# Threshold that chooses between the factored attention path and the general softmax path

A Trainium2 kernel in raw Bass, reviewed for correctness before it was run.

## The reference

~~~python
import numpy as np
import jax
import jax.numpy as jnp
def _softmax(x, axis=-1):
    return jax.nn.softmax(x, axis=axis)
def _gelu(x):
    return jax.nn.gelu(x, approximate=True)
def _silu(x):
    return jax.nn.silu(x)
def _sigmoid(x):
    return jax.nn.sigmoid(x)
def _layernorm(x, axis=-1, eps=1e-05):
    m = jnp.mean(x, axis=axis, keepdims=True)
    v = jnp.var(x, axis=axis, keepdims=True)
    return (x - m) / jnp.sqrt(v + eps)
def _scatter_add(tgt, idx, src, axis=0):
    return tgt.at[idx].add(src)
def _segment_sum(src, seg, n):
    return jax.ops.segment_sum(src, seg, n)
kernel_name = 'mk_adj_preln_d1_adj_r2_326f29'
def setup_inputs(seed: int=0):
    np.random.seed(seed)
    _w = jnp.asarray
    def _rec_inputs():
        import jax
        import jax.numpy as jnp
        _gk = jax.random.key(seed)
        x = -0.0006058 + 1.001 * jax.random.normal(jax.random.fold_in(_gk, 1), (4096, 128), jnp.float32)
        _w = (1.0 + jnp.arange(4096, dtype=jnp.float32)) ** (-0.5)
        _w = _w / _w.mean()
        _pij = jnp.clip(0.00390625 * _w[:, None] * _w[None, :], 0.0, 1.0)
        _a = jax.random.uniform(jax.random.fold_in(_gk, 2), (4096, 4096)) < _pij
        adj = _a.astype(jnp.int32)
        return (x, adj)
    x, adj = _rec_inputs()
    def _L0_gnn_setup():
        import jax, jax.numpy as jnp
        import numpy as np
        N, F = (4000, 128)
        NEG_SLOPE = 0.2
        key = jax.random.key(seed)
        k1, k2, k3, k4, k5, k6, k7 = jax.random.split(key, 7)
        node_embeddings = jax.random.normal(k1, (N, F), dtype=jnp.float32)
        adj_matrix = jax.random.randint(k2, (N, N), 0, 2, dtype=jnp.int32)
        s = 1.0 / np.sqrt(F)
        W_w = jax.random.uniform(k3, (F, F), dtype=jnp.float32, minval=-s, maxval=s)
        W_b = jax.random.uniform(k4, (F,), dtype=jnp.float32, minval=-s, maxval=s)
        s2 = 1.0 / np.sqrt(2 * F)
        a_src = jax.random.uniform(k5, (F,), dtype=jnp.float32, minval=-s2, maxval=s2)
        a_dst = jax.random.uniform(k6, (F,), dtype=jnp.float32, minval=-s2, maxval=s2)
        a_b = jax.random.uniform(k7, (), dtype=jnp.float32, minval=-s2, maxval=s2)
        return {'node_embeddings': node_embeddings, 'adj_matrix': adj_matrix, 'W_w': W_w, 'W_b': W_b, 'a_src': a_src, 'a_dst': a_dst, 'a_b': a_b}
    _L0_gnn_all = _L0_gnn_setup()
    _L0_gnn_in = {k: v for k, v in _L0_gnn_all.items() if k in ('W_w', 'W_b', 'a_src', 'a_dst', 'a_b')}
    del _L0_gnn_all
    return {'x': x, 'adj': adj, 'L0_gnn_W_w': _L0_gnn_in['W_w'], 'L0_gnn_W_b': _L0_gnn_in['W_b'], 'L0_gnn_a_src': _L0_gnn_in['a_src'], 'L0_gnn_a_dst': _L0_gnn_in['a_dst'], 'L0_gnn_a_b': _L0_gnn_in['a_b']}
def reference(x, adj, L0_gnn_W_w, L0_gnn_W_b, L0_gnn_a_src, L0_gnn_a_dst, L0_gnn_a_b):
    import jax
    import jax.numpy as jnp
    def _L0_gnn_ref(node_embeddings, adj_matrix, W_w, W_b, a_src, a_dst, a_b):
        import jax, jax.numpy as jnp
        import numpy as np
        N, F = (4000, 128)
        NEG_SLOPE = 0.2
        H = node_embeddings @ W_w.T + W_b
        e = (H @ a_src)[:, None] + (H @ a_dst)[None, :] + a_b
        e = jnp.where(adj_matrix == 0, -jnp.inf, e)
        e = jnp.where(e >= 0, e, NEG_SLOPE * e)
        attn = jax.nn.softmax(e, axis=1)
        return attn @ H
    h = jnp.maximum(_layernorm(x, axis=-1), 0.0)
    x = x + _L0_gnn_ref(h, adj, L0_gnn_W_w, L0_gnn_W_b, L0_gnn_a_src, L0_gnn_a_dst, L0_gnn_a_b)
    return x
_drawn_inputs = setup_inputs
def setup_inputs(seed=0):
    import zlib
    import numpy as np
    out = dict(_drawn_inputs(seed))
    spreads = {}
    factors = {'L0_gnn_a_src': 8.0, 'L0_gnn_a_dst': 5.812}
    for name, (base, spread) in spreads.items():
        noise = np.random.default_rng([zlib.crc32(name.encode()), seed]).standard_normal(out[name].shape)
        drawn = base * np.exp(spread * noise) if base else spread * noise
        out[name] = jnp.asarray(drawn.astype(out[name].dtype))
    for name, factor in factors.items():
        out[name] = (out[name] * factor).astype(out[name].dtype)
    return out
~~~

## The kernel before

This version passed the check below.

~~~python
from contextlib import ExitStack
import concourse.bass as bass
from concourse import mybir
def graph_attention_kernel(nc, x, adj, W_w, W_b, a_src, a_dst, a_b, constants, out):
    f32, f16, f8 = mybir.dt.float32, mybir.dt.float16, mybir.dt.float8e4
    i32, u32 = mybir.dt.int32, mybir.dt.uint32
    ALU = mybir.AluOpType
    ACT = mybir.ActivationFunctionType
    AX = mybir.AxisListType
    N, F = x.shape
    P = 128
    Q, C, B, K = 4, 8, 32, 4
    TILES = N // P
    H_GROUPS = -(-TILES // 3)
    EPS, SLOPE = 1e-5, 0.2
    ONE = 2.0 ** 14
    H_NORM = float(F) ** 0.5 * 1.001
    MASKED = -3e38
    RING = 4
    LEAD = RING - 1
    AHEAD = 16 + 2 * RING - 1
    SPREAD = 10.0
    ACT_SIGNS = (1, 2)
    PAD = F + 1
    S, T_ = PAD, PAD + 1
    GLOB = 5
    HG = 3
    EDGE = 0x38383838
    x_v = x.rearrange("(q c b k) f -> q b c (k f)", q=Q, c=C, b=B, k=K)
    adj_q = adj.rearrange("(s c a k) (q j) -> c k s q a j", s=Q, c=C, a=B, k=K, q=Q)
    adj_rows = adj.rearrange("(q c b k) j -> c k q b j", q=Q, c=C, b=B, k=K)
    out_rows = out.rearrange("(q c b k) f -> c k q b f", q=Q, c=C, b=B, k=K)
    ctx = ExitStack()
    with ctx:
        def sb(name, shape, dt=f32):
            return ctx.enter_context(nc.sbuf_tensor(name, shape, dt))
        def sem(name):
            return ctx.enter_context(nc.semaphore(name))
        x_sb = sb("x_sb", [P, TILES, F])
        xn = sb("xn", [P, TILES, F])
        AT = sb("AT", [P, 2, C, 512], u32)
        hT = AT[:, 1].bitcast(f32).rearrange("p c i -> p (c i)")
        raw = sb("raw", [P, RING, 2, 1024], i32)
        adj8 = sb("adj8", [P, RING, 2048], f8)
        lo_mask = sb("lo_mask", [P, RING, 512], u32)
        hi_mask = sb("hi_mask", [P, RING, 512], u32)
        BD = sb("BD", [P, TILES, 2, 2, PAD], f16)
        nt_col = sb("nt_col", [P, TILES])
        BD_col = sb("BD_col", [P, 2, TILES])
        AC_col = sb("AC_col", [P, 2, TILES])
        red = sb("red", [P, 3])
        top3 = sb("top3", [3, 1])
        glob_w = sb("glob_w", [3, GLOB])
        glob = sb("glob", [P, GLOB])
        ga = sb("ga", [P, 4, 2 * PAD])
        acc = sb("acc", [P, 4, 2 * PAD])
        tot = sb("tot", [P, 4, PAD + 1])
        attn = sb("attn", [P, 4, F])
        res = sb("res", [P, 4, F])
        H = sb("H", [P, TILES, F + 3])
        s_col, t_col = H[:, :, S], H[:, :, T_]
        prod = xn[:].rearrange("p t f -> p (t f)")[:, 0:3 * 2 * K * PAD].rearrange(
            "p (r x k f) -> p r x k f", r=3, x=2, k=K)
        W_sb = sb("W_sb", [F, F])
        Ws = sb("Ws", [F, F])
        w_aug = sb("w_aug", [F, F + 2])
        consts = sb("consts", [P, P + 8])
        ident = consts[:, 0:P]
        ones = sb("ones", [P, P])
        diag_b = sb("diag_b", [P, P])
        diag_e = sb("diag_e", [P, P])
        bias_row = sb("bias_row", [P, F + 2])
        e_bc = sb("e_bc", [P, F])
        w_src_bc = sb("w_src_bc", [F, P])
        w_dst_bc = diag_b
        bias_bc = sb("bias_bc", [F, P])
        b_col = sb("b_col", [F, 1])
        a_cols = sb("a_cols", [F, 2])
        ab_bc = sb("ab_bc", [P, 1])
        vec = sb("vec", [P, 16])
        stats = sb("stats", [P, TILES, 6])
        mean = sb("mean", [P, TILES])
        var = sb("var", [P, TILES])
        rstd = sb("rstd", [P, TILES])
        tmp = sb("tmp", [P, TILES])
        s_bc = sb("s_bc", [P, N])
        flag = sb("flag", [P, 4], i32)
        t_bc = s_bc
        g_adj = raw[:, 0:2].rearrange("p r s j -> p (r s j)")
        g_pen = AT[:, 0].bitcast(f32).rearrange("p c i -> p (c i)")
        g_e = xn.rearrange("p t f -> p (t f)")
        g_pt = lo_mask[:, 0:2].bitcast(f32).rearrange("p r (k i) -> p r k i", k=K)
        g_max = sb("g_max", [P, 2])
        g_den = sb("g_den", [P, 1])
        g_out = res[:, 0]
        ps = ctx.enter_context(nc.psum_tensor("ps", [P, 8, 512], f32))
        small_in = sem("small_in")
        x_in = [sem(f"x_in{i}") for i in range(4)]
        ssq_ready = sem("ssq_ready")
        scaled_ready = sem("scaled_ready")
        weights_in_psum = sem("weights_in_psum")
        weights_ready = sem("weights_ready")
        var_ready = sem("var_ready")
        std_ready = sem("std_ready")
        xn_ready = sem("xn_ready")
        xnT_in_psum = sem("xnT_in_psum")
        hT_ready = sem("hT_ready")
        H_in_psum = sem("H_in_psum")
        H_ready = sem("H_ready")
        w_dst_ready = sem("w_dst_ready")
        tbc_in_psum = sem("tbc_in_psum")
        tbc_ready = sem("tbc_ready")
        dve_order = sem("dve_order")
        act_gate = sem("act_gate")
        pe_gate = sem("pe_gate")
        sbc_in_psum = sem("sbc_in_psum")
        sbc_ready = sem("sbc_ready")
        red_ready = sem("red_ready")
        red_in_psum = sem("red_in_psum")
        glob_w_ready = sem("glob_w_ready")
        glob_in_psum = sem("glob_in_psum")
        glob_ready = sem("glob_ready")
        flag_ready = sem("flag_ready")
        BD_ready = sem("BD_ready")
        AC_logs = sem("AC_logs")
        AC_ready = sem("AC_ready")
        prod_ready = sem("prod_ready")
        tables_ready = sem("tables_ready")
        tables_hi_ready = sem("tables_hi_ready")
        raw_in = [sem(f"raw_in{i}") for i in range(RING)]
        raw_converted = sem("raw_converted")
        halves_turned = sem("halves_turned")
        act_signs = sem("act_signs")
        dve_signs = sem("dve_signs")
        lo_masks = sem("lo_masks")
        masks_ready = sem("masks_ready")
        steps_used = sem("steps_used")
        group_done = sem("group_done")
        ga_ready = sem("ga_ready")
        banks_free = sem("banks_free")
        sums_read = sem("sums_read")
        divisors_ready = sem("divisors_ready")
        attn_ready = sem("attn_ready")
        res_ready = sem("res_ready")
        res_stored = [sem(f"res_stored{i}") for i in range(4)]
        g_adj_in = sem("g_adj_in")
        g_adj_free = sem("g_adj_free")
        g_e_ready = sem("g_e_ready")
        g_p_ready = sem("g_p_ready")
        g_pT_in_psum = sem("g_pT_in_psum")
        g_pT_ready = sem("g_pT_ready")
        g_pt_used = sem("g_pt_used")
        g_out_ready = sem("g_out_ready")
        g_out_stored = sem("g_out_stored")
        block = ctx.enter_context(nc.Block())
        @block.sync
        def _(sp):
            for i in range(4):
                for c in (2 * i, 2 * i + 1):
                    sp.dma_start(x_sb[:, K * c:K * c + K, :].rearrange("p k f -> p (k f)"),
                                 x_v[:, :, c, :]).then_inc(x_in[i], 16)
            def load(h, c, k, pair):
                for i in range(2):
                    sp.dma_start(raw[:, h % RING, i, :], adj_q[c, k, 2 * pair + i]).then_inc(raw_in[h % RING], 16)
            for h in range(8 + RING):
                if h >= RING:
                    sp.wait_ge(raw_converted, h - RING + 1)
                load(h, h // 8, h % 8 // 2, h % 2)
            sp.wait_ge(flag_ready, 1)
            fast = sp.value_load(flag[0:1, 0:1], min_val=0, max_val=1)
            with sp.If(fast == 1):
                for i in range(K):
                    sp.sem_inc(res_stored[i], 16)
                def store(m):
                    for k in range(K):
                        sp.wait_ge(res_ready, 4 * m + (k + 5))
                        sp.dma_start(out_rows[m, k], res[:, k, :]).then_inc(res_stored[k], 16)
                def loads(m, r0, r1):
                    for r in range(r0, r1):
                        sp.wait_ge(raw_converted, 8 * m + (r - RING + 1))
                        load(r, m + r // 8, r % 8 // 2, r % 2)
                loads(0, 8 + RING, AHEAD)
                with sp.Fori(0, C - 3) as m:
                    store(m)
                    loads(m, AHEAD, AHEAD + 8)
                store(C - 3)
                loads(C - 3, AHEAD, 24)
                store(C - 2)
                store(C - 1)
                for i in range(K):
                    sp.wait_ge(res_stored[i], 16 + 16 * C)
            with sp.Else():
                for i in range(RING):
                    sp.wait_ge(raw_in[i], 32 * 3)
                sp.sem_inc(g_out_stored, 16)
                with sp.Fori(0, C) as c:
                    for k in range(K):
                        t = c * K + k
                        sp.wait_ge(g_adj_free, t + 1)
                        sp.dma_start(g_adj[:], adj_rows[c, k]).then_inc(g_adj_in, 16)
                        sp.wait_ge(g_out_ready, t + 2)
                        sp.dma_start(out_rows[c, k], g_out).then_inc(g_out_stored, 16)
                sp.wait_ge(g_out_stored, 16 * TILES + 16)
        @block.scalar
        def _(act):
            act.dma_start(W_sb[:], W_w[:, :]).then_inc(small_in, 16)
            act.dma_start(consts[:], constants[:, :]).then_inc(small_in, 16)
            act.dma_start(b_col[:], W_b.rearrange("(f o) -> f o", o=1)).then_inc(small_in, 16)
            act.dma_start(a_cols[:, 0:1], a_src.rearrange("(f o) -> f o", o=1)).then_inc(small_in, 16)
            act.dma_start(a_cols[:, 1:2], a_dst.rearrange("(f o) -> f o", o=1)).then_inc(small_in, 16)
            act.dma_start(ab_bc[:], a_b[0:1, 0:1].partition_broadcast(P)).then_inc(small_in, 16)
            act.wait_ge(small_in, 96)
            nc.scalar.activation(Ws[:], W_sb[:], ACT.Square, accum_out=vec[:, 0:1]).then_inc(ssq_ready, 1)
            act.wait_ge(ssq_ready, 1)
            nc.scalar.activation(vec[:, 1:2], vec[:, 0:1], ACT.Sqrt).then_inc(ssq_ready, 1)
            def convert(h, at):
                act.wait_ge(raw_in[at % RING], (h // RING if isinstance(h, int) else h) * 32 + 32)
                if at >= RING:
                    act.wait_ge(halves_turned, at - RING + 1)
                nc.scalar.activation(adj8[:, at % RING, :], raw[:, at % RING].rearrange("p s j -> p (s j)"),
                                     ACT.Sign, saturate=False).then_inc(raw_converted, 1)
            convert(0, 0)
            act.wait_ge(var_ready, 1)
            nc.scalar.activation(rstd[:], var[:], ACT.Sqrt).then_inc(std_ready, 1)
            nc.scalar.activation(vec[:, 7:8], vec[:, 0:1], ACT.Exp, scale=0.0)
            def spread_s(g):
                act.wait_ge(sbc_in_psum, g + 1)
                nc.scalar.activation(s_bc[:, 512 * g:512 * g + 512], ps[:, 5 + g % 2, :], ACT.Identity,
                                     bias=bias_row[:, F:F + 1]).then_inc(sbc_ready, 1)
            act.wait_ge(weights_ready, 2)
            for g in range(8):
                act.wait_ge(xnT_in_psum, g + 1)
                nc.scalar.activation(hT[:, 512 * g:512 * g + 512], ps[:, g % 2, :], ACT.Relu).then_inc(hT_ready, 1)
                if g >= 1:
                    spread_s(g - 1)
                if g < 7:
                    convert(g + 1, g + 1)
            spread_s(7)
            act.wait_ge(glob_ready, 1)
            nc.scalar.activation(BD_col[:, 0], t_col, ACT.Exp, bias=glob[:, 0:1])
            nc.scalar.activation(BD_col[:, 1], t_col, ACT.Exp, bias=glob[:, 1:2], scale=SLOPE).then_inc(BD_ready, 1)
            act.wait_ge(AC_logs, 1)
            nc.scalar.activation(AC_col[:], AC_col[:], ACT.Exp).then_inc(AC_ready, 1)
            act.wait_ge(flag_ready, 1)
            fast = act.value_load(flag[0:1, 0:1], min_val=0, max_val=1)
            with act.If(fast == 1):
                def tables_hi(c):
                    act.wait_ge(prod_ready, c + 1)
                    nc.scalar.activation(BD[:, K * c:K * c + K, :, 0, :],
                                         prod[:, c % 3].rearrange("p x k f -> p k x f"),
                                         ACT.Copy).then_inc(tables_hi_ready, 1)
                def step(m, r, build=False, turn=True):
                    c, ss = r % 8, m + r // 8
                    if build:
                        tables_hi(c)
                    if turn:
                        act.wait_ge(raw_in[r % RING], m * 64 + (32 * (r // RING) + 96))
                        act.wait_ge(halves_turned, 8 * m + (r + 5))
                        act.sem_inc(act_gate, 1)
                        nc.scalar.activation(adj8[:, r % RING, :], raw[:, r % RING].rearrange("p s j -> p (s j)"),
                                             ACT.Sign, saturate=False).then_inc(raw_converted, 1)
                    act.wait_ge(steps_used, 8 * m + (r + 1))
                    act.sem_inc(act_gate, 1)
                    signs = lo_mask[:, r % RING].bitcast(mybir.dt.int8).rearrange("p (i k) -> p k i", k=K)
                    for k in range(ACT_SIGNS[c % 2]):
                        last = nc.scalar.activation(signs[:, k], s_bc[:, bass.ds(ss * 512, 512)], ACT.Sign,
                                                    bias=H[:, K * c + k, T_:T_ + 1])
                    last.then_inc(act_signs, 1)
                def evict(m):
                    for k in range(K):
                        if k < K - 1:
                            act.wait_ge(group_done, 3 * m + (k + 1))
                        else:
                            act.wait_ge(steps_used, 8 * m + (8 + RING))
                        if k == 0:
                            act.wait_ge(sums_read, m + 1)
                        act.sem_inc(act_gate, 1)
                        nc.scalar.activation(ga[:, k, :], ps[:, k, 0:2 * PAD], ACT.Copy,
                                             scale=AC_col[:, 0, bass.ds(4 * m + k, 1)]).then_inc(ga_ready, 1)
                act.wait_ge(AC_ready, 1)
                act.wait_ge(sbc_ready, 8)
                for r in range(LEAD):
                    step(0, r, build=True)
                for r in range(LEAD, LEAD + 8):
                    step(0, r, build=r < 8)
                evict(0)
                with act.Fori(1, C - 2) as m:
                    for r in range(LEAD, LEAD + 8):
                        step(m, r)
                    evict(m)
                for r in range(LEAD, LEAD + 8):
                    step(C - 2, r, turn=r < 8)
                evict(C - 2)
                for r in range(LEAD, 8):
                    step(C - 1, r, turn=False)
                evict(C - 1)
            with act.Else():
                for g in range(8):
                    act.wait_ge(tbc_in_psum, g + 1)
                    nc.scalar.activation(t_bc[:, 512 * g:512 * g + 512], ps[:, 4 + g % 2, :], ACT.Identity,
                                         bias=bias_row[:, F + 1:F + 2]).then_inc(tbc_ready, 1)
                with act.Fori(0, TILES) as t:
                    act.wait_ge(g_e_ready, t + 1)
                    nc.scalar.activation(g_e[:, :], g_e[:, :], ACT.Exp, bias=g_max[:, 1:2]).then_inc(g_p_ready, 1)
                    for g in range(8):
                        act.wait_ge(g_pT_in_psum, t * 8 + g + 1)
                        if g >= 2:
                            act.wait_ge(g_pt_used, t * 8 + (g + 7))
                        nc.scalar.copy(g_pt[:, g % 2], ps[:, g % 2, :].rearrange("p (a b) -> p a b", a=4)
                                       ).then_inc(g_pT_ready, 1)
        @block.vector
        def _(dve):
            order = [0]
            def link(ins):
                order[0] += 1
                ins.then_inc(dve_order, 1)
                dve.wait_ge(dve_order, order[0])
            V = nc.vector
            at_v = AT[:].rearrange("p x c (k q a) -> p x k q c a", k=K, q=Q)
            def turn(parity, r):
                for i in range(2):
                    last = V.transpose(at_v[:, parity, r // 2, 2 * (r % 2) + i],
                                       adj8[:, r % RING, 1024 * i:1024 * i + 1024].bitcast(u32)
                                       .rearrange("p (c b) -> p c b", c=C))
                last.then_inc(halves_turned, 1)
            V.memset(ones[:], 1.0)
            V.memset(red[:], 0.0)
            V.memset(H[:, :, 0:1], ONE)
            def statistics(i):
                dve.wait_ge(x_in[i], 32)
                for t in range(8 * i, 8 * i + 8):
                    last = V.bn_stats(stats[:, t, :], x_sb[:, t, :])
                return last
            statistics(0)
            dve.wait_ge(small_in, 96)
            link(V.scalar_tensor_tensor(out=vec[:, 2:3], in0=b_col[:], scalar=-1.0, in1=b_col[:],
                                        op0=ALU.mult, op1=ALU.max))
            dve.wait_ge(ssq_ready, 2)
            link(V.scalar_tensor_tensor(out=vec[:, 3:4], in0=vec[:, 1:2], scalar=H_NORM, in1=vec[:, 2:3],
                                        op0=ALU.mult, op1=ALU.add))
            link(V.tensor_scalar(red[:, 2:3], vec[:, 3:4], 1e-15, 1e37, ALU.max, ALU.min))
            link(V.tensor_scalar(vec[:, 4:5].bitcast(i32), red[:, 2:3].bitcast(i32), 0x7F800000, None,
                                 ALU.bitwise_and))
            link(V.reciprocal(vec[:, 5:6], vec[:, 4:5]))
            link(V.tensor_scalar(vec[:, 5:6], vec[:, 5:6], ONE, None, ALU.mult))
            link(V.tensor_scalar(vec[:, 6:7], b_col[:], vec[:, 5:6], None, ALU.mult))
            V.tensor_scalar(Ws[:], W_sb[:], vec[:, 5:6], None, ALU.mult)
            V.tensor_scalar(diag_b[:], ident, vec[:, 6:7], None, ALU.mult)
            V.tensor_scalar(diag_e[:], ident, vec[:, 4:5], None, ALU.mult)
            V.tensor_scalar(bias_bc[:], ones[:], b_col[:], None, ALU.mult).then_inc(scaled_ready, 1)
            statistics(1)
            statistics(2)
            dve.wait_ge(weights_in_psum, 1)
            V.tensor_copy(w_aug[:], ps[:, 7, 0:F + 2]).then_inc(weights_ready, 1)
            V.tensor_copy(e_bc[:], ps[:, 7, 2 * F + 4:3 * F + 4])
            link(V.tensor_copy(bias_row[:], ps[:, 7, F + 2:2 * F + 4]))
            V.tensor_scalar(bias_row[:, F:F + 1], bias_row[:, F:F + 1], ab_bc[:], None, ALU.add)
            dve.wait_ge(weights_ready, 1)
            V.tensor_scalar(w_src_bc[:], ones[:], w_aug[:, F:F + 1], None, ALU.mult).then_inc(weights_ready, 1)
            link(statistics(3))
            V.tensor_tensor(var[:], stats[:, :, 2], stats[:, :, 5], ALU.add)
            V.tensor_tensor(mean[:], stats[:, :, 1], stats[:, :, 4], ALU.add)
            link(V.tensor_tensor(tmp[:], stats[:, :, 1], stats[:, :, 4], ALU.subtract))
            V.tensor_tensor(tmp[:], tmp[:], tmp[:], ALU.mult)
            V.tensor_scalar(mean[:], mean[:], 0.5, None, ALU.mult)
            link(V.tensor_scalar(var[:], var[:], 1.0 / F, EPS, ALU.mult, ALU.add))
            V.scalar_tensor_tensor(out=var[:], in0=tmp[:], scalar=0.25, in1=var[:],
                                   op0=ALU.mult, op1=ALU.add).then_inc(var_ready, 1)
            dve.wait_ge(std_ready, 1)
            link(V.reciprocal(rstd[:], rstd[:]))
            link(V.tensor_tensor(tmp[:], rstd[:], rstd[:], ALU.mult))
            link(V.tensor_tensor(tmp[:], tmp[:], var[:], ALU.mult))
            link(V.tensor_scalar(tmp[:], tmp[:], -0.5, 1.5, ALU.mult, ALU.add))
            link(V.tensor_tensor(rstd[:], rstd[:], tmp[:], ALU.mult))
            def take_H(i):
                dve.wait_ge(H_in_psum, i + 1)
                n = min(HG, TILES - HG * i)
                V.tensor_tensor(H[:, HG * i:HG * i + n, 1:F + 3],
                                ps[:, 2 + i % 3, 0:n * (F + 2)].rearrange("p (a f) -> p a f", a=n),
                                bias_row[:].unsqueeze(1).to_broadcast([P, n, F + 2]), ALU.add).then_inc(H_ready, 1)
            taken = 0
            for g in range(10):
                if g < 8:
                    for t in range(4 * g, 4 * g + 4):
                        last = V.tensor_scalar(xn[:, t, :], x_sb[:, t, :], mean[:, t:t + 1], rstd[:, t:t + 1],
                                               ALU.subtract, ALU.mult)
                    last.then_inc(xn_ready, 1)
                while taken < H_GROUPS and (min(HG * taken + HG, TILES) <= 4 * (g - 1) or g == 9):
                    take_H(taken)
                    taken += 1
                if 1 <= g < 9:
                    dve.wait_ge(raw_converted, g)
                    turn(0, g - 1)
            dve.wait_ge(H_ready, H_GROUPS)
            V.tensor_reduce(red[:, 0:1], t_col, AX.X, ALU.max)
            link(V.tensor_scalar(nt_col[:], t_col, -1.0, None, ALU.mult))
            V.tensor_reduce(red[:, 1:2], nt_col[:], AX.X, ALU.max).then_inc(red_ready, 1)
            dve.wait_ge(red_in_psum, 1)
            link(V.tensor_reduce(top3[:], ps[0:3, 7, 0:P], AX.X, ALU.max))
            V.tensor_scalar(glob_w[:], consts[0:3, P:P + GLOB], top3[:], None, ALU.mult).then_inc(glob_w_ready, 1)
            dve.wait_ge(glob_in_psum, 1)
            V.tensor_copy(glob[:], ps[:, 7, 0:GLOB]).then_inc(glob_ready, 1)
            dve.wait_ge(glob_ready, 1)
            V.tensor_scalar(tmp[:], s_col, 0.8, glob[:, 4:5], ALU.mult, ALU.add)
            link(V.tensor_scalar(vec[:, 8:9], glob[:, 3:4], 1e15, None, ALU.is_le))
            V.tensor_scalar(AC_col[:, 0], tmp[:], 0.0, None, ALU.min)
            V.tensor_scalar(AC_col[:, 1], tmp[:], -1.0, 0.0, ALU.mult, ALU.min).then_inc(AC_logs, 1)
            V.scalar_tensor_tensor(out=flag[:, 0:1], in0=glob[:, 2:3], scalar=SPREAD, in1=vec[:, 8:9],
                                   op0=ALU.is_le, op1=ALU.mult).then_inc(flag_ready, 1)
            dve.wait_ge(flag_ready, 1)
            fast = dve.value_load(flag[0:1, 0:1], min_val=0, max_val=1)
            with dve.If(fast == 1):
                dve.sem_inc(banks_free, 4)
                dve.sem_inc(sums_read, 1)
                def tables_lo(c):
                    dve.wait_ge(tables_hi_ready, c + 1)
                    V.tensor_tensor(BD[:, K * c:K * c + K, :, 1, :], prod[:, c % 3].rearrange("p x k f -> p k x f"),
                                    BD[:, K * c:K * c + K, :, 0, :], ALU.subtract).then_inc(tables_ready, 1)
                def step(m, parity, r, build=False, turned=True):
                    c, ss = r % 8, m + r // 8
                    dve.wait_ge(steps_used, 8 * m + (r + 1))
                    signs = lo_mask[:, r % RING].bitcast(mybir.dt.uint8).rearrange("p (i k) -> p k i", k=K)
                    for k in range(ACT_SIGNS[c % 2], K):
                        last = V.tensor_scalar(signs[:, k], s_bc[:, bass.ds(ss * 512, 512)],
                                               nt_col[:, K * c + k:K * c + k + 1], float(EDGE & 255), ALU.is_lt, ALU.mult)
                    last.then_inc(dve_signs, 1)
                    if turned:
                        if r == 8:
                            dve.wait_ge(masks_ready, 8 * m + 8)
                        dve.wait_ge(raw_converted, 8 * m + (r + 9))
                        turn((parity + r // 8 + 1) % 2, r % 8)
                    if build:
                        tables_lo(c)
                    dve.wait_ge(dve_signs, 8 * m + (r + 1))
                    dve.wait_ge(act_signs, 8 * m + (r + 1))
                    if c == 0:
                        dve.wait_ge(halves_turned, 8 * ss + 8)
                    adjT = AT[:, (parity + r // 8) % 2, c, :]
                    V.scalar_tensor_tensor(out=lo_mask[:, r % RING], in0=adjT, scalar=EDGE, in1=lo_mask[:, r % RING],
                                           op0=ALU.bitwise_and, op1=ALU.bitwise_and).then_inc(lo_masks, 1)
                    dve.wait_ge(lo_masks, 8 * m + (r + 1))
                    V.scalar_tensor_tensor(out=hi_mask[:, r % RING], in0=adjT, scalar=EDGE, in1=lo_mask[:, r % RING],
                                           op0=ALU.bitwise_and, op1=ALU.bitwise_xor).then_inc(masks_ready, 1)
                def evict(m):
                    for k in range(K):
                        dve.wait_ge(ga_ready, 4 * m + (k + 1))
                        V.scalar_tensor_tensor(out=acc[:, k, :], in0=ps[:, 4 + k, 0:2 * PAD],
                                               scalar=AC_col[:, 1, bass.ds(4 * m + k, 1)], in1=ga[:, k, :],
                                               op0=ALU.mult, op1=ALU.add).then_inc(banks_free, 1)
                def divide(m):
                    dve.wait_ge(banks_free, 4 * m + 8)
                    V.tensor_tensor(tot[:, :, 0:PAD], acc[:, :, 0:PAD], acc[:, :, PAD:2 * PAD],
                                    ALU.add).then_inc(sums_read, 1)
                    dve.wait_ge(sums_read, m + 2)
                    V.reciprocal(tot[:, :, PAD], tot[:, :, 0]).then_inc(divisors_ready, 1)
                    dve.wait_ge(divisors_ready, m + 1)
                    dve.wait_ge(res_ready, 4 * m + 4)
                    for k in range(K):
                        V.scalar_tensor_tensor(out=attn[:, k, :], in0=tot[:, k, 1:PAD],
                                               scalar=tot[:, k, PAD:PAD + 1], in1=e_bc[:],
                                               op0=ALU.mult, op1=ALU.mult).then_inc(attn_ready, 1)
                dve.wait_ge(sbc_ready, 8)
                dve.wait_ge(AC_ready, 1)
                for r in range(LEAD):
                    step(0, 0, r, build=True)
                for r in range(LEAD, LEAD + 8):
                    step(0, 0, r, build=r < 8)
                evict(0)
                divide(0)
                with dve.Fori(0, (C - 4) // 2) as pair:
                    for odd in (1, 0):
                        m = 2 * pair + (2 - odd)
                        for r in range(LEAD, LEAD + 8):
                            step(m, odd, r)
                        evict(m)
                        divide(m)
                for m in (C - 3, C - 2):
                    for r in range(LEAD, LEAD + 8):
                        step(m, m % 2, r, turned=m < C - 2 or r < 8)
                    evict(m)
                    divide(m)
                for r in range(LEAD, 8):
                    step(C - 1, 1, r, turned=False)
                evict(C - 1)
                divide(C - 1)
            with dve.Else():
                dve.wait_ge(halves_turned, 8)
                V.tensor_scalar(w_dst_bc[:], ones[:], w_aug[:, F + 1:F + 2], None, ALU.mult).then_inc(w_dst_ready, 1)
                dve.wait_ge(tbc_ready, 8)
                pen_v = g_pen[:].rearrange("p (c k q b) -> p q c b k", c=C, k=K, q=Q)
                adj_v = g_adj[:].rearrange("p (q c b k) -> p q c b k", q=Q, c=C, b=B)
                base = order[0]
                LINKS = 6
                dve.sem_inc(g_adj_free, 1)
                dve.sem_inc(g_out_ready, 1)
                with dve.Fori(0, TILES) as t:
                    step = [0]
                    def glink(ins):
                        step[0] += 1
                        ins.then_inc(dve_order, 1)
                        dve.wait_ge(dve_order, t * LINKS + (base + step[0]))
                    dve.wait_ge(g_adj_in, t * 16 + 16)
                    for q in range(Q):
                        last = V.tensor_scalar(pen_v[:, q], adj_v[:, q], 0.0, MASKED, ALU.is_equal, ALU.mult)
                    last.then_inc(g_adj_free, 1)
                    dve.wait_ge(g_pt_used, t * 8 + 8)
                    glink(V.tensor_scalar(g_e[:, :], t_bc[:], H[:, bass.ds(t, 1), S], None, ALU.add))
                    glink(V.scalar_tensor_tensor(out=g_e[:, :], in0=g_e[:, :], scalar=SLOPE, in1=g_e[:, :],
                                                 op0=ALU.mult, op1=ALU.max))
                    glink(V.tensor_tensor(g_e[:, :], g_e[:, :], g_pen[:], ALU.add))
                    glink(V.tensor_reduce(g_max[:, 0:1], g_e[:, :], AX.X, ALU.max))
                    V.tensor_scalar(g_max[:, 1:2], g_max[:, 0:1], -1e38, -1.0, ALU.max, ALU.mult).then_inc(g_e_ready, 1)
                    dve.wait_ge(g_pt_used, t * 8 + 16)
                    glink(V.reciprocal(g_den[:], ps[:, 2, 0:1]))
                    dve.wait_ge(g_out_stored, t * 16 + 16)
                    glink(V.scalar_tensor_tensor(out=g_out, in0=ps[:, 2, 1:PAD], scalar=g_den[:], in1=e_bc[:],
                                                 op0=ALU.mult, op1=ALU.mult))
                    V.tensor_tensor(g_out, g_out, x_sb[:, bass.ds(t, 1), :].rearrange("p o f -> p (o f)"),
                                    ALU.add).then_inc(g_out_ready, 1)
        @block.gpsimd
        def _(pool):
            pool.wait_ge(flag_ready, 1)
            pool.wait_ge(BD_ready, 1)
            fast = pool.value_load(flag[0:1, 0:1], min_val=0, max_val=1)
            with pool.If(fast == 1):
                pool.sem_inc(res_ready, 4)
                for c in range(C):
                    if c >= 3:
                        pool.wait_ge(tables_ready, c - 2)
                    for part in range(2):
                        last = nc.gpsimd.tensor_tensor(
                            prod[:, c % 3, part], H[:, K * c:K * c + K, 0:PAD],
                            BD_col[:, part, K * c:K * c + K].unsqueeze(2).to_broadcast([P, K, PAD]), ALU.mult)
                    last.then_inc(prod_ready, 1)
                with pool.Fori(0, C) as m:
                    for k in range(K):
                        pool.wait_ge(attn_ready, 4 * m + (k + 1))
                        pool.wait_ge(res_stored[k], m * 16 + 16)
                        nc.gpsimd.tensor_tensor(res[:, k, :], attn[:, k, :],
                                                x_sb[:, bass.ds(4 * m + k, 1), :].rearrange("p o f -> p (o f)"),
                                                ALU.add).then_inc(res_ready, 1)
        @block.tensor
        def _(pe):
            T = nc.tensor
            pe.wait_ge(small_in, 96)
            pe.wait_ge(scaled_ready, 1)
            T.transpose(ps[:, 7, 0:F], Ws[:], ident)
            T.matmul(ps[:, 7, F:F + 2], W_sb[:], a_cols[:], start=True, stop=True)
            T.matmul(ps[:, 7, F + 2:2 * F + 2], ones[:], diag_b[:], start=True, stop=True)
            T.matmul(ps[:, 7, 2 * F + 2:2 * F + 4], bias_bc[:], a_cols[:], start=True, stop=True)
            T.matmul(ps[:, 7, 2 * F + 4:3 * F + 4], ones[:], diag_e[:], start=True,
                     stop=True).then_inc(weights_in_psum, 1)
            for g in range(9):
                if g < 8:
                    pe.wait_ge(xn_ready, g + 1)
                    if g >= 2:
                        pe.wait_ge(hT_ready, g - 1)
                    for a in range(4):
                        last = T.transpose(ps[:, g % 2, P * a:P * a + P], xn[:, 4 * g + a, :], ident)
                    last.then_inc(xnT_in_psum, 1)
                if g >= 1:
                    if g == 1:
                        pe.wait_ge(weights_ready, 2)
                    pe.wait_ge(hT_ready, g)
                    if g >= 3:
                        pe.wait_ge(sbc_ready, g - 2)
                    T.matmul(ps[:, 5 + (g - 1) % 2, :], w_src_bc[:], hT[:, 512 * g - 512:512 * g],
                             start=True, stop=True).then_inc(sbc_in_psum, 1)
                    for t in range(4 * g - 4, 4 * g):
                        i, a = t // HG, t % HG
                        if a == 0 and i >= 3:
                            pe.wait_ge(H_ready, i - 2)
                        last = T.matmul(ps[:, 2 + i % 3, a * (F + 2):(a + 1) * (F + 2)], hT[:, P * t:P * t + P],
                                        w_aug[:], start=True, stop=True)
                        if a == HG - 1 or t == TILES - 1:
                            last.then_inc(H_in_psum, 1)
            pe.wait_ge(red_ready, 1)
            T.transpose(ps[0:3, 7, 0:P], red[:], ident).then_inc(red_in_psum, 1)
            pe.wait_ge(glob_w_ready, 1)
            T.matmul(ps[:, 7, 0:GLOB], ones[0:3, :], glob_w[:], start=True, stop=True).then_inc(glob_in_psum, 1)
            pe.wait_ge(flag_ready, 1)
            fast = pe.value_load(flag[0:1, 0:1], min_val=0, max_val=1)
            with pe.If(fast == 1):
                pe.wait_ge(sbc_ready, 8)
                pe.sem_inc(steps_used, RING)
                tables = BD[:].rearrange("p t x y f -> p t x (y f)")
                with pe.Fori(0, C) as ss:
                    for c in range(C):
                        pe.wait_ge(masks_ready, 8 * ss + (c + 1))
                        pe.sem_inc(pe_gate, 1)
                        los = lo_mask[:, c % RING].bitcast(f8).rearrange("p (i k) -> p k i", k=K)
                        his = hi_mask[:, c % RING].bitcast(f8).rearrange("p (i k) -> p k i", k=K)
                        for g in range(K):
                            if c == 0:
                                pe.wait_ge(banks_free, 4 * ss + (g + 1))
                                pe.sem_inc(pe_gate, 1)
                            for k in range(K):
                                first, final = c == 0 and k == 0, c == C - 1 and k == K - 1
                                T.matmul(ps[:, g, 0:2 * PAD], his[:, k, P * g:P * g + P], tables[:, K * c + k, 0],
                                         start=first, stop=final)
                                last = T.matmul(ps[:, 4 + g, 0:2 * PAD], los[:, k, P * g:P * g + P],
                                                tables[:, K * c + k, 1], start=first, stop=final)
                            if c == C - 1 and g < K - 1:
                                last.then_inc(group_done, 1)
                        last.then_inc(steps_used, 1)
            with pe.Else():
                pe.wait_ge(w_dst_ready, 1)
                for g in range(8):
                    if g >= 2:
                        pe.wait_ge(tbc_ready, g - 1)
                    T.matmul(ps[:, 4 + g % 2, :], w_dst_bc[:], hT[:, 512 * g:512 * g + 512],
                             start=True, stop=True).then_inc(tbc_in_psum, 1)
                pe.wait_ge(H_ready, H_GROUPS)
                pe.sem_inc(g_pt_used, 8)
                with pe.Fori(0, TILES) as t:
                    pe.wait_ge(g_p_ready, t + 1)
                    for g in range(9):
                        if g < 8:
                            if g >= 2:
                                pe.wait_ge(g_pT_ready, t * 8 + g - 1)
                            for k in range(K):
                                last = T.transpose(ps[:, g % 2, P * k:P * k + P], g_e[:, P * (K * g + k):P * (K * g + k) + P], ident)
                            last.then_inc(g_pT_in_psum, 1)
                        if g >= 1:
                            pe.wait_ge(g_pT_ready, t * 8 + g)
                            if g == 1:
                                pe.wait_ge(g_out_ready, t + 1)
                            for k in range(K):
                                last = T.matmul(ps[:, 2, 0:PAD], g_pt[:, (g - 1) % 2, k], H[:, 4 * (g - 1) + k, 0:PAD],
                                                start=(g == 1 and k == 0), stop=(g == 8 and k == K - 1))
                            last.then_inc(g_pt_used, 1)
_INS = ['x', 'adj', 'L0_gnn_W_w', 'L0_gnn_W_b', 'L0_gnn_a_src', 'L0_gnn_a_dst', 'L0_gnn_a_b']
def _constants(np):
    a = np.zeros((128, 136), np.float32)
    a[:, :128] = np.eye(128, dtype=np.float32)
    a[:3, 128:133] = [[-1, -0.2, 1, 0, 0.8], [0, 0, 1, 0, 0], [0, 0, 0, 1, 0]]
    return a
def kernel(**inputs):
    import numpy as _np
    import concourse.bacc as _bacc
    from concourse import mybir as _mybir
    from concourse.bass_utils import run_bass_kernel_spmd as _run
    nc = _bacc.Bacc("TRN2", target_bir_lowering=False, num_devices=1)
    arrays, args = {}, []
    for name in _INS + ['constants']:
        a = _constants(_np) if name == 'constants' else _np.ascontiguousarray(inputs[name])
        if a.ndim == 0 or a.shape == (1,):
            a = a.reshape(1, 1)
        arrays[f"in_{name}"] = a
        args.append(nc.dram_tensor(f"in_{name}", a.shape, _mybir.dt.from_np(a.dtype), kind="ExternalInput").ap())
    shape = inputs['x'].shape
    args.append(nc.dram_tensor("out_0", shape, _mybir.dt.float32, kind="ExternalOutput").ap())
    graph_attention_kernel(nc, *args)
    r = _run(nc, [arrays], core_ids=[0])
    return r.results[0]["out_0"]
~~~

## The change

The kernel has two branches: a factored path that uses products of exponentials with 0/1 masks, and a general path that builds, masks and exponentiates each row of scores. The choice depends on the spread of the destination scores, computed on the chip as `glob[:, 2:3]` and compared with `SPREAD`. Lowering `SPREAD` from 10 to 1 limits the factored path to inputs with very flat scores and sends the rest through the general path. Both branches are meant to give the same output.

~~~diff
--- before.py
+++ after.py
@@ -18,9 +18,9 @@
     MASKED = -3e38
     RING = 4
     LEAD = RING - 1
     AHEAD = 16 + 2 * RING - 1
-    SPREAD = 10.0
+    SPREAD = 1.0
     ACT_SIGNS = (1, 2)
     PAD = F + 1
     S, T_ = PAD, PAD + 1
     GLOB = 5
~~~

## The check

The check is the build for the chip, then a run in the instruction-level simulator with its race detector on. The run must end, and the outputs must be finite and agree with the reference within bounds. The ways it can end:

A. it passes
B. a data race: two accesses to the same memory (SBUF, PSUM or DRAM) that nothing orders, a PSUM bank conflict among them
C. a semaphore race: a wait that different increments can meet, or an increment or clear that is not ordered with a wait and can change what the wait sees
D. deadlock or hang: instructions wait on each other for ever, whether the build finds the cycle, the simulator stops, or the run times out
E. NaN or inf turns up in an output or on the way
F. wrong values: finite, but they differ from the reference by more than the check allows
G. a read of memory that was never written or still holds another tile's data, or an access out of bounds
H. the build refuses the kernel: no space, an operand or instruction that the hardware rules do not allow, or a check of the builder such as low-precision accumulation
I. the chip stops the program with an error

## The review, before the run

**Which branch runs.** `glob[2]` is max t − min t. The folded weight W^T a_dst has component variance (1/3)·(0.0625·5.812)²/3 ≈ 0.0147. A relu of a unit normal has variance about 0.34. The variance of t is therefore about 128·0.0147·0.34 ≈ 0.64, so sigma is about 0.8 and the range over 4096 nodes is about 5 to 6.5. That is below 10 and above 1. Before the change `flag` was 1; now it is 0 and every `Else` runs. The earlier pass says nothing about how those branches behave when executed.

**Entry to the general path, SBUF.**
- `g_adj` reuses `raw[:, 0:2]`. SP has waited for `raw_converted` 8 and for `raw_in[i]` at 96, which is three loads of 32 per slot. Safe.
- `g_pen` reuses `AT[:, 0]`. DVE waits `halves_turned` 8. Safe.
- `w_dst_bc` reuses `diag_b`. Its PE reader finished before `weights_in_psum`. Safe.
- `g_e` reuses `xn`. `H_in_psum` puts the transposes before it. Safe.
- `t_bc` reuses `s_bc`. ACT is the only writer in both phases, nothing reads the old contents here, and each `t_bc` write waits `tbc_in_psum`, which PE posts after `sbc_ready` 6 and, for `g >= 2`, after `tbc_ready` g−1.

**Entry to the general path, PSUM.** The broadcast loop does `T.matmul(ps[:, 4 + g % 2, :], w_dst_bc[:], ...)` and waits `tbc_ready` only for `g >= 2`. So g=0 takes bank 4 and g=1 takes bank 5 with no wait between them.
- Bank 4 was last read by `take_H(8)` on DVE, before `w_dst_ready`. Safe.
- Bank 5 was last read by ACT. `spread_s(g)` reads `ps[:, 5 + g % 2, :]`, so `spread_s(6)` reads bank 5 and `spread_s(7)` reads bank 6.

What tells PE that `spread_s(6)` has finished?
- In the preamble PE waits `pe.wait_ge(sbc_ready, g - 2)`. The largest value is 6 at g=8, which covers only `spread_s(0..5)`.
- `hT_ready` 8 comes from Relu 7, which ACT issues before `spread_s(6)`.
- Later PE waits are `red_ready`, `glob_w_ready`, `flag_ready` and `w_dst_ready`, all from DVE.
- The last ACT event DVE has observed by then is Relu 7, through PE and `H_in_psum`. `raw_converted` 8 is `convert(7)`, earlier still. DVE waits `sbc_ready` and `AC_ready` only in its fast branch.

No chain leads from the ACT read to the PE write. The fast branch has `pe.wait_ge(sbc_ready, 8)` at its head; the `Else` has no equivalent. In time the read should be over well before the write, so the values should be right. A detector working from semaphore order should still report an unordered ACT read and PE write on bank 5. The Trainium skill's PSUM page asks for a semaphore guard by bank and quadrant when two engines share one.

**The 32-trip loop.**
- `g_pt_used` starts at 8 and gains 8 per trip. ACT's wait `t * 8 + (g + 7)` is exactly the use of slot g−2. DVE's waits 8t+8 and 8t+16 match.
- `g_pT_ready`: PE's wait 8t+g−1 frees bank g%2, and 8t+8 closes the trip.
- `g_out_ready` starts at 1. PE's wait t+1 protects bank 2, and SP's wait t+2 protects the store.
- `g_out_stored` starts at 16. Each store is issued only after DVE has seen the previous one complete, so one DMA is in flight per semaphore.
- `g_adj_free` and `g_adj_in` alternate in the same way.
- `LINKS = 6` matches six `glink` calls, and the fast branch adds nothing to `order[0]`.
- No circular wait was found.

**Layout and numerics.** `pen_v` uses (c k q b), matching the tile-major columns of `hT`; `adj_v` uses the node order (q c b k). e − 3e38 stays finite and its Exp gives 0. Column 0 of `H` holds `ONE`, and `e_bc` restores the power of two. `s_col` carries a_b, and `t_bc` carries its bias. An empty row would give NaN, but the earlier pass had finite outputs on the same adjacency.

**Build.** Both branches were built before; only an immediate differs.

**Least trusted place.** The second broadcast matmul of the general path, into bank 5.

Chances: A 19%, B 71%, C 2%, D 2%, E 1%, F 2%, G 1%, H 1%, I 1%.

Forecast: B

## The result

The version failed with a data race.

~~~text
PsumBankConflict: PSUM bank conflict (core 0): PE WRITE(ps) and the earlier Activation READ(ps) both use PSUM bank 5, partitions 0-31, and nothing orders them: the earlier instruction is Activation instruction #33 and engine PE is only synchronized with Activation instructions through #32. Two engines may not access one 2048-byte PSUM bank within the same 32-partition quadrant at the same time, reads included and whether or not their bytes overlap (here partitions 0-127 on Activation and 0-127 on PE): the bank is one single-ported RAM per partition and the hardware does not arbitrate. On trn2 the NEFF runs to completion and NRT reports TRAINIUM_NC_ERROR_TYPE_PSUM_COLLISION (NRT_EXEC_COMPLETED_WITH_ERR, code 1004), a colliding read can return corrupted data and a colliding Activation or DVE write is mostly dropped; measured for every pairing of a PE write, an Activation read or write and a DVE read or write in one block, clean across quadrants and across banks. Order the two with a semaphore wait, or put them on different banks. (neuron-cc's scheduler fences such pairs, in a pass concourse does not run; Tile serializes the accesses to each PSUM bank.)
Prior Instruction I-465 : ACT Activation wait:S[sbc_in_psum]>=7 out=[dt.float32@s_bc_set+3072:[[4096, 128], [1, 512]]] in=[dt.float32@ps_set+2560:[[4096, 128], [1, 512]], dt.float32@bias_row_set+128:[[130, 128], [1, 1]], 1, 0] func=ActivationFunctionType.Identity  update:S[sbc_ready]++1
Current Instruction I-2597 :  PE Matmult out=[dt.float32@ps_set+2560:[[4096, 128], [1, 512]]] in=[dt.float32@AT_set+4608:[[8192, 128], [1, 512]], dt.float32@diag_b_set:[[128, 128], [1, 128]]] start_tensor_calc=True stop_tensor_calc=True tile_size=(128, 128) tile_position=(0, 0)  update:S[tbc_in_psum]++1
~~~

## Why

The changed constant only selects a different branch. `SPREAD` is read once, in the `flag` computation `op0=ALU.is_le`. With 1.0 in place of 10.0 the flag becomes 0 on these inputs and SP, ACT, DVE and PE each take their `Else`. The message shows this, because a matmul whose operand is `diag_b_set`, the storage of `w_dst_bc`, with output in bank 5 is issued only in PE's `Else`. The fault was already in that branch.

**The earlier instruction.** I-465 waits `S[sbc_in_psum]>=7`, writes `s_bc_set+3072` (512·6) and reads `ps_set+2560` (512·5). That is `spread_s(6)`, which reads `ps[:, 5 + g % 2, :]` at g=6, bank 5.

**The later instruction.** I-2597 writes `ps_set+2560` and streams `AT_set+4608`. `hT` is `AT[:, 1]`, which begins at element 4096, so this is `hT[:, 512:1024]`. It is trip g=1 of `T.matmul(ps[:, 4 + g % 2, :], w_dst_bc[:], ...)`, also bank 5.

**What PE knows of ACT at that point.**
- In the preamble, `pe.wait_ge(sbc_ready, g - 2)` reaches at most 6, at g=8. That covers `spread_s(0)` to `spread_s(5)`.
- `pe.wait_ge(hT_ready, g)` reaches 8, which covers Relu 7. ACT issues Relu 7 immediately before `spread_s(6)`.
- The waits after the preamble, `red_ready`, `glob_w_ready`, `flag_ready` and `w_dst_ready`, are posted by DVE. By then DVE has seen no ACT instruction later than Relu 7.
- The loop's own `pe.wait_ge(tbc_ready, g - 1)` applies only for `g >= 2`, one trip too late.

The tool's numbers agree. ACT issues 6 `dma_start` calls, then 5 activations before the loop, 2 at g=0, 3 at each of g=1 to 6, and then Relu 7 and `spread_s(6)`. If waits are left out of the count, those two are #32 and #33. The message says PE is synchronized "through #32" and that the reader is #33.

**Why the earlier version passed.** PE's fast branch opens with `pe.wait_ge(sbc_ready, 8)`, which orders all eight reads before its matmuls. The `Else` lacks that line. The `Else` was built before but not executed on these inputs.

**Repair.** No repair is shown. The smallest one is a line such as `pe.wait_ge(sbc_ready, 8)` in PE's `Else`, before the `tbc` loop (not run). It is a real cure, since PE would then wait for the completion of the ACT read. A count of 7 is enough for this pair, because `sbc_ready` is raised only by ACT, in order, and the `Else` does not write bank 6; 8 matches the fast branch. The wait cannot block, because `spread_s(7)` needs only the eighth `sbc_in_psum`, which PE posts in the preamble.

Setting `SPREAD` back to 10.0 would make this input pass again, as the earlier run shows. It only avoids the branch, and any input with a larger spread would still reach the unordered pair. The two-bank rotation and the `tbc_ready` waits inside the loop are correct in themselves.

**Not settled.** The message names only this conflict. Whether the rest of the general path, its 32-trip loop included, would pass the check once the wait is added is not shown. The actual spread of t is not printed either; only the branch taken is known.

## On a chip

The Trainium skill's PSUM page says the hardware does not arbitrate such accesses: an overlap raises `PSUM_COLLISION`, and the colliding read can return wrong data, here in `s_bc`, which the general path overwrites as `t_bc` without reading it; the run would still end with status 1004. By the code, the ACT read is next after Relu 7 while the PE write comes only after several DVE and PE hand-offs, so an overlap looks unlikely in ordinary timing. Nothing rules it out, and no chip run is shown.

## The review in hindsight

The review named the cause, the pair of instructions and the letter. The first deciding step was to work out that `flag` flips, so that the earlier run executed none of the `Else` code.

The second was to ask, for each bank the broadcast loop writes, who read it last and which wait proves that read finished. For bank 5 it counted the preamble wait: "The largest value is 6 at g=8, which covers only `spread_s(0..5)`." It then followed the indirect route through DVE and found that it ends at Relu 7. The tool's "#33" and "through #32" are those same two instructions.

Comparing the heads of the two PE branches confirmed it, since one has `pe.wait_ge(sbc_ready, 8)` and the other does not. The review also kept the likely timing apart from the missing order, and so did not accept "the read should be over well before the write" as proof. The run gives no ground for a correction.

## What to carry to other kernels

When a change to a threshold or flag sends execution into another branch, review that branch as new code, because an earlier pass that did not execute it shows little more than that it builds. At its entry, list for each PSUM bank the last access by every engine in the shared preamble, and find the wait that proves its completion. A loop that waits only from its third trip leaves its first two writes resting on whatever came before. Compare the opening waits of sibling branches: one that stands in only one of them is a place to count semaphore values.
